# A change to a kernel

A Trainium2 kernel in raw Bass. Each change is traced through the code before it is run; then its result is given, and at the end why.

## The inputs

From the reference program:

~~~python
kernel_name = 'mk_vit_tower_d2_tok_img768_r4_a18938'
~~~

The reference program's inputs, by name, type and shape:

~~~text
x: float32 [64, 96, 96, 3]
L0_tok_gamma: float32 [3840]
L0_tok_beta: float32 [3840]
L0_tok_W: float32 [3840, 192]
L0_tok_b: float32 [192]
L0_attn_W_qkv: float32 [12, 16, 48]
L0_attn_b_qkv: float32 [12, 48]
L0_attn_W_out: float32 [192, 192]
L0_attn_b_out: float32 [192]
L0_ffn_qkv_w: float32 [192, 2304]
L0_ffn_qkv_b: float32 [2304]
L0_ffn_q_norm_w: float32 [64]
L0_ffn_q_norm_b: float32 [64]
L0_ffn_k_norm_w: float32 [64]
L0_ffn_k_norm_b: float32 [64]
L0_ffn_wg_w: float32 [192, 10]
L0_ffn_wg0_w: float32 [192, 2]
L0_ffn_wg1_w: float32 [192, 2]
L0_ffn_proj_w: float32 [768, 192]
L0_ffn_proj_b: float32 [192]
L1_attn_w_qkv: float32 [2304, 192]
L1_attn_w_out: float32 [192, 768]
L1_attn_b_out: float32 [192]
L1_attn_scale: float32 [12]
L1_ffn_w1: float32 [12, 192]
L1_ffn_w2: float32 [3072, 12]
L1_ffn_w_mfc: float32 [3072, 192]
L1_ffn_w_proj: float32 [192, 3072]
~~~

## The kernel

This version passes the check below. Parts that the changes do not touch are left out, as marked.

~~~python
from contextlib import ExitStack
import numpy as np
import concourse.bass as bass
from concourse import mybir
F32 = mybir.dt.float32
F32R = mybir.dt.float32r
BF16 = mybir.dt.bfloat16
U32 = mybir.dt.uint32
ALU = mybir.AluOpType
ACT = mybir.ActivationFunctionType
AX = mybir.AxisListType
IMAGES, SIDE, CHANNELS, PATCH = 64, 96, 3, 16
DIM, HEADS = 192, 12
# ... lines 14 to 16 left out
GT = GROUP_IMAGES * TOKENS
# ... lines 18 to 21 left out
GROUPS = 22
# ... lines 23 to 34 left out
GATES = 14
# ... lines 36 to 39 left out
def build_in(nc, ins, out, ctx):
# ... lines 41 to 65 left out
    v_bias = fixed("v_bias", [GT, 384])
# ... lines 67 to 71 left out
    QC = 2304 + GATES
# ... lines 73 to 80 left out
    bank = [ctx.enter_context(nc.psum_tensor(f"bank{i}", [128, 512], F32)) for i in range(8)]
    loaded = {n: sem("ld_" + n) for n in ("const", "wB", "small", "rawC", "rawD", "tokw", "tokx0", "tokx1",
                                            "ffn", "rawU", "wdn")}
    done = {n: sem("done_" + n) for n in ("A", "B", "C", "D", "E1", "E2")}
# ... lines 85 to 92 left out
    B = Attention("B", shared, weights=wB, qk_bias=qk_bias, v_bias=v_bias, wout=oB, bias=out_bias[0:1, 0, :],
# ... lines 94 to 101 left out
    def _(sp):
# ... lines 103 to 105 left out
        for dst, name in ((wB[:, :, :, :], "wB"), (qk_bias[:, :], "qk_bias"), (v_bias[:, :], "v_bias")):
# ... lines 107 to 113 left out
        phase_end(sp, "B")
# ... lines 115 to 121 left out
    def _(pe):
# ... lines 123 to 128 left out
        B.tensor(pe)
        phase_end(pe, "B")
# ... lines 131 to 140 left out
    def _(act):
# ... lines 142 to 145 left out
        B.scalar(act, beside=prep.scalar)
        phase_end(act, "B")
# ... lines 148 to 157 left out
    def _(dve):
# ... lines 159 to 165 left out
        B.vector(dve, beside=prep.vector)
        phase_end(dve, "B")
# ... lines 168 to 177 left out
    def _(pool):
# ... lines 179 to 181 left out
        phase_end(pool, "B")
# ... lines 183 to 189 left out
def phase_tokenizer(nc, ctx, sem, plan, bank, h, ident, ones, loaded, weights_at):
# ... lines 191 to 207 left out
    s_xn, s_T, s_Tev, s_out, s_h = (sem("A_" + n) for n in ("xn", "T", "Tev", "out", "h"))
# ... lines 209 to 230 left out
    def vector(dve):
# ... lines 232 to 257 left out
        def evacuate(c):
            for j in range(CHUNK_GROUPS):
                n = c * CHUNK_GROUPS + j
                dve.wait_ge(s_out, n + 1)
                dve.tensor_tensor(h[:, n, :], obank[n % 2][0:GT, 0:DIM], bias_bc[:, :], ALU.add).then_inc(s_h, 1)
        for k in range(SHIFTS):
            for t in range(KT):
# ... lines 265 to 267 left out
                else:
                    dve.wait_ge(s_w, (k - 1) * KT + t + 1)
                    dve.scalar_tensor_tensor(out=wtok[:, t, :], in0=w5[:, k, t, :], scalar=scale,
                                             in1=wtok[:, t, :], op0=ALU.mult, op1=ALU.add).then_inc(s_w, 1)
# ... lines 272 to 282 left out
    def scalar(act):
        for c in range(CHUNKS):
# ... lines 285 to 296 left out
            act.activation(sums[:, 4, :], sums[:, 3, :], ACT.Exp, scale=-0.5).then_inc(s_rstd, 1)
            for w in range(PER_SIDE):
                for q in range(3):
# ... lines 300 to 303 left out
                    act.copy(xT[:, 3 * q:3 * q + 3, :, w],
                             tbank[n % 4][0:GT, 0:3 * GT].rearrange("p (t n) -> p t n", t=3)).then_inc(s_Tev, 1)
    def gpsimd(pool):
        for c in range(CHUNKS):
            pool.wait_ge(s_rstd, c + 1)
            for w in range(PER_SIDE):
# ... lines 310 to 312 left out
                pool.tensor_scalar(as_window(xn[n % 3]), window(xraw[c % 2], w), sums[:, 1, w:w + 1],
                                   sums[:, 4, w:w + 1], ALU.add, ALU.mult).then_inc(s_xn, 1)
    def tensor(pe):
# ... lines 316 to 325 left out
        for c in range(CHUNKS):
            for w in range(PER_SIDE):
                m = c * PER_SIDE + w
                pe.wait_ge(s_xn, m + 1)
                for q in range(3):
# ... lines 331 to 333 left out
                    for t in range(3):
                        mm = pe.transpose(tbank[n % 4][0:GT, t * GT:(t + 1) * GT],
                                          xn[m % 3][:, (3 * q + t) * GT:(3 * q + t + 1) * GT], ident[0:GT, 0:GT])
                    mm.then_inc(s_T, 1)
            pe.wait_ge(s_Tev, 3 * PER_SIDE * (c + 1))
            for j in range(CHUNK_GROUPS):
# ... lines 340 to 343 left out
                for t in range(KT):
                    mm = pe.matmul(obank[n % 2][0:GT, 0:DIM],
                                   xT[:, t, rows * j:rows * (j + 1), :].rearrange("p a b -> p (a b)"),
                                   wtok[:, t, :], start=(t == 0), stop=(t == KT - 1))
                mm.then_inc(s_out, 1)
    p.load, p.vector, p.scalar, p.gpsimd, p.tensor = load, vector, scalar, gpsimd, tensor
    return p
def weight_prep(nc, sem, plan, loaded, splitC, splitD):
# ... lines 352 to 360 left out
    s_mean, s_centred, s_hi, s_lo, s_zero = (sem("W_" + n) for n in ("mean", "centred", "hi", "lo", "zero"))
# ... lines 362 to 374 left out
    def vector(dve, g):
# ... lines 376 to 378 left out
        t, lo, hi = centred[n]
        v = t[lo:hi, 0:1536].rearrange("p (a d) -> p a d", d=64)
        if g % 2 == 0:
            dve.wait_ge(loaded["rawC"], 80)
            dve.tensor_reduce(mean[lo:hi, n, :], v, AX.X, ALU.add).then_inc(s_mean, 1)
        else:
            dve.wait_ge(s_mean, n + 1)
            m = mean[lo:hi, n, :].unsqueeze(2).to_broadcast([hi - lo, 24, 64])
            dve.scalar_tensor_tensor(out=v, in0=m, scalar=-1.0 / 64, in1=v, op0=ALU.mult, op1=ALU.add)\
               .then_inc(s_centred, 1)
    def scalar(act, g):
        if g == 5:
            act.wait_ge(s_centred, 1)
            act.copy(splitC[0][:, :], raw0[:, :]).then_inc(s_hi, 1)
        if g == 7:
            act.wait_ge(s_centred, 2)
            act.copy(splitC[2][:, :], raw1[:, :]).then_inc(s_hi, 1)
        if g == 8:
            act.wait_ge(s_centred, 3)
            act.wait_ge(s_zero2, 1)
            act.copy(splitC[3][64:65, :], rawb[64:65, :]).then_inc(s_hi, 1)
        if g == 9:
            act.copy(splitC[3][96:97, :], rawb[96:97, :]).then_inc(s_hi, 1)
        if g == 15:
            act.wait_ge(loaded["rawD"], 48)
            act.copy(splitD[0][:, :], raw0[:, 0:QD]).then_inc(s_hi, 1)
        if g == 16:
            act.copy(splitD[2][:, :], raw1[:, 0:QD]).then_inc(s_hi, 1)
# ... lines 407 to 429 left out
def nth(g, per, k):
    return g * per + k + 1
def after(eng, s, count):
    if count > 0:
        eng.wait_ge(s, count)
def attention_buffers(plan, limit):
    class Buf:
        pass
    b = Buf()
    two = range(2)
    b.stats = [plan(f"t_stats{s}", [GT, 6]) for s in two]
    b.mv = [plan(f"t_mv{s}", [GT, 2]) for s in two]
    b.logv = [plan(f"t_logv{s}", [GT, 1]) for s in two]
    b.rstd = [plan(f"t_rstd{s}", [GT, 1]) for s in two]
    b.xf = [plan(f"t_xf{s}", [GT, 256]) for s in two]
    b.xb = [plan(f"t_xb{s}", [LO, 3, GT]) for s in two]
    b.xt = [plan(f"t_xt{s}", [128, 2, GT]) for s in two]
    b.xh = [plan(f"t_xh{s}", [128, 2, GT], F32R) for s in two]
# ... lines 448 to 460 stand in the diff
    b.rsum = plan("t_rsum", [GT, HEADS])
    b.rinv = plan("t_rinv", [GT, HEADS])
    b.gate = [plan(f"t_gate{s}", [GT, HEADS]) for s in two]
    b.g = [plan(f"t_g{s}", [GT, 16]) for s in two]
    b.g10 = [plan(f"t_g10{s}", [GT, 16]) for s in two]
    b.top = [plan(f"t_top{s}", [GT, 8]) for s in two]
    b.pick = [plan(f"t_pick{s}", [GT, 8]) for s in two]
    b.gone = [plan(f"t_gone{s}", [GT, 16]) for s in two]
    b.gs = [plan(f"t_gs{s}", [GT, 16]) for s in two]
    assert plan.at <= limit, (plan.at, limit)
    return b
class Attention:
    gate_ops = 19
    def __init__(self, kind, buf, weights, wout, bias, nc, sem, bank, h, ident, ones, owner, other,
                 qk_affine=None, head_scale=None, qk_bias=None, v_bias=None):
        self.kind, self.b, self.w, self.wout, self.bias = kind, buf, weights, wout, bias
        self.h, self.ident, self.ones, self.owner, self.other = h, ident, ones, owner, other
        self.qk_affine, self.head_scale, self.qk_bias, self.v_bias = qk_affine, head_scale, qk_bias, v_bias
        self.qbank, self.sbank, self.tbank = bank[0:2], bank[2:4], bank[4:6]
        self.pv = bank[6:8]
        small = kind == "B"
        self.rows = 32 if small else 64
        self.per_tile = 128 // self.rows
# ... lines 484 to 492 stand in the diff
        self.pv_split = [3] if small else [4, 2]
        names = ("stats mv log rstd xf T Tev xh xl Q Qev sq ss norm qn S max exp rinv rg pn PV PVev "
                 "O h gate_d gate_a init").split()
        absent = {"B": "xh xl sq ss norm qn rg gate_d gate_a", "C": "", "D": "rg gate_d gate_a"}[kind].split()
        self.s = {n: sem(f"{kind}_{n}") for n in names if n not in absent}
        self.xf_ops = 1 if small else 2
        self.inits = {"B": 1, "C": 11, "D": 1}[kind]
    def turned(self, what, g, n=0):
        return self.turns.index((what, g, n)) + 1 if g >= 0 else 0
    def turn_bank(self, what, g, n=0):
        return self.tbank[self.turns.index((what, g, n)) % 2]
    def head(self, m):
        c, n = divmod(m, 3)
        return c + 4 * n if self.per_tile == 4 else c % 2 + 2 * (n + 3 * (c // 2))
    def slot(self, hd):
        return [self.head(m) for m in range(HEADS)].index(hd)
    def head_rows(self, hd):
        lo = self.rows * (hd % self.per_tile)
        return lo, lo + self.rows
    def vector(self, dve, beside=None):
        s, b, kind = self.s, self.b, self.kind
# ... lines 514 to 518 left out
        def norm_apply(g):
# ... lines 520 to 522 left out
            after(dve, s["Tev"], self.turned("x", g - 2))
            dve.tensor_scalar(b.xf[k][:, 0:DIM], x, b.mv[k][:, 0:1], b.rstd[k][:, 0:1],
                              ALU.subtract, ALU.mult).then_inc(s["xf"], 1)
            if kind != "B":
                dve.tensor_scalar(b.xf[k][:, DIM:256], x[:, 128:DIM], b.mv[k][:, 0:1], b.rstd[k][:, 0:1],
                                  ALU.subtract, ALU.mult).then_inc(s["xf"], 1)
        def split_hi(g):
            k = g % 2
            after(dve, s["Tev"], self.turned("x", g))
            after(dve, s["Q"], nth(g - 2, self.q_per, self.q_per - 1))
            dve.tensor_copy(b.xh[k][:, :, :], b.xt[k][:, :, :]).then_inc(s["xh"], 1)
            dve.tensor_copy(b.xe[k][0:LO, :], b.xt[k][0:LO, 1, :]).then_inc(s["xh"], 1)
        def squares_sum(g, m):
# ... lines 536 to 538 left out
            if kind == "C":
                dve.tensor_reduce(b.ss[k][:, 12 * m:12 * m + 12], v.rearrange("p (a d) -> p a d", d=64),
                                  AX.X, ALU.add).then_inc(s["ss"], 1)
            else:
                dve.tensor_reduce(b.ss[k][:, 64 * m:64 * m + 64], v.rearrange("p (a d) -> p d a", d=64),
                                  AX.X, ALU.add).then_inc(s["ss"], 1)
# ... lines 545 to 547 left out
        def normalise(g, m):
            k = g % 2
            v = b.raw[k][:, 768 * m:768 * m + 768].rearrange("p (a d) -> p a d", d=64)
            if kind == "C":
                after(dve, s["norm"], nth(g, 4, 2 * m + 1))
                r = b.rn[k][:, 12 * m:12 * m + 12].unsqueeze(2).to_broadcast([GT, 12, 64])
            else:
                after(dve, s["norm"], nth(g, 8, 4 * m + 3))
                r = b.rn[k][:, 64 * m:64 * m + 64].unsqueeze(1).to_broadcast([GT, 12, 64])
            dve.tensor_tensor(v, v, r, ALU.mult).then_inc(s["qn"], 1)
        def row_max(g, c):
            after(dve, s["S"], nth(g, 4, c))
            dve.tensor_reduce(b.nmax[:, 3 * c:3 * c + 3],
                              self.sbank[c % 2][0:GT, 0:3 * GT].rearrange("p (a n) -> p a n", n=GT),
                              AX.X, ALU.max, negate=True).then_inc(s["max"], 1)
        def weigh(g, c):
            k = g % 2
            sl = slice(3 * c, 3 * c + 3)
            first = self.head(3 * c)
            heads = slice(first, first + 2 * self.per_tile + 1, self.per_tile)
            after(dve, s["exp"], nth(g, 12, 3 * c + 2))
            dve.reciprocal(b.rinv[:, sl], b.rsum[:, sl]).then_inc(s["rinv"], 1)
            after(dve, s["rinv"], nth(g, 4, c))
            if kind == "C":
                if c == 0:
                    after(dve, s["gate_d"], nth(g, self.gate_ops, self.gate_ops - 1))
# ... lines 574 to 580 stand in the diff
            x = self.h[:, g, :]
# ... lines 582 to 595 stand in the diff
                n[0] += 1
                if needed:
                    after(dve, s["gate_d"], nth(g, self.gate_ops, n[0] - 1))
            after(dve, s["Qev"], nth(g, self.q_per, 5))
            step(dve.tensor_reduce(gs[:, 0:1], logits[:, 0:10], AX.X, ALU.max), False)
            step(dve.tensor_reduce(gs[:, 1:3], pair(logits[:, 10:14]), AX.X, ALU.max))
            step(dve.tensor_scalar(gv[:, 0:10], logits[:, 0:10], gs[:, 0:1], None, ALU.subtract), False)
            step(dve.tensor_tensor(pair(gv[:, 10:14]), pair(logits[:, 10:14]),
                                   gs[:, 1:3].unsqueeze(2).to_broadcast([GT, 2, 2]), ALU.subtract))
            after(dve, s["gate_a"], nth(g, 1, 0))
            step(dve.tensor_reduce(gs[:, 0:1], gv[:, 0:10], AX.X, ALU.add), False)
            step(dve.tensor_reduce(gs[:, 1:3], pair(gv[:, 10:14]), AX.X, ALU.add))
            step(dve.reciprocal(gs[:, 3:6], gs[:, 0:3]))
            step(dve.tensor_scalar(g10[:, 0:10], gv[:, 0:10], gs[:, 3:4], None, ALU.mult), False)
            step(dve.tensor_tensor(pair(gv[:, 10:14]), pair(gv[:, 10:14]),
                                   gs[:, 4:6].unsqueeze(2).to_broadcast([GT, 2, 2]), ALU.mult))
            step(dve.max(b.top[k][:, :], g10[:, :]))
# ... lines 613 to 617 left out
            step(dve.tensor_reduce(gs[:, 6:7], gv[:, 0:10], AX.X, ALU.add))
# ... lines 619 to 623 left out
            assert n[0] == self.gate_ops
        if kind == "B":
# ... lines 626 to 645 left out
        norm_apply(1)
        if kind == "B":
            values_in(0)
        else:
            for n in range(2):
                split_hi(n)
            for m in range(2):
                squares_sum(0, m)
                normalise(0, m)
            if kind == "C":
                gates(0)
        for g in range(GROUPS):
            more, more2 = g + 1 < GROUPS, g + 2 < GROUPS
            row_max(g, 0)
            if more2:
                norm_apply(g + 2)
            row_max(g, 1)
# ... lines 663 to 687 stand in the diff
                beside(dve, g)
        residual(GROUPS - 1)
    def gpsimd(self, pool):
        s, b = self.s, self.b
        def squares(g, m):
            k = g % 2
            after(pool, s["Qev"], nth(g, self.q_per, 2 * m + 1))
            if self.kind == "C":
                after(pool, s["ss"], nth(g - 1, 2, m))
            else:
                after(pool, s["ss"], nth(g - 1, 4, 2 * m))
            if g == 0 or m == 1:
                after(pool, s["xl"], nth(min(g + 1, GROUPS - 1), 2, 1))
            v = b.raw[k][:, 768 * m:768 * m + 768]
            pool.tensor_tensor(b.sq[:, 768 * m:768 * m + 768], v, v, ALU.mult).then_inc(s["sq"], 1)
        def split_lo(g):
            k = g % 2
# ... lines 705 to 718 left out
        for g in range(GROUPS):
            if g + 1 < GROUPS:
                squares(g + 1, 0)
            if g + 2 < GROUPS:
                split_lo(g + 2)
            if g + 1 < GROUPS:
                squares(g + 1, 1)
    def scalar(self, act, beside=None):
        s, b, kind = self.s, self.b, self.kind
        def norm_root(g):
# ... lines 729 to 732 left out
            act.activation(b.rstd[k][:, :], b.logv[k][:, :], ACT.Exp, scale=-0.5).then_inc(s["rstd"], 1)
        def copy_x(g):
            k = g % 2
            after(act, s["T"], self.turned("x", g))
            t = self.turn_bank("x", g)
            if kind == "B":
                act.copy(b.xb[k][:, :, :], t[0:LO, 0:3 * GT].rearrange("p (a n) -> p a n", a=3)).then_inc(s["Tev"], 1)
            else:
                after(act, s["xl"], nth(g - 2, 2, 1))
                after(act, s["xh"], nth(g - 2, 2, 1))
                act.copy(b.xt[k][:, :, :], t[:, 0:2 * GT].rearrange("p (a n) -> p a n", a=2)).then_inc(s["Tev"], 1)
        def copy_chunk(g, c):
            k = g % 2
            after(act, s["Q"], nth(g, self.q_per, c))
            src = self.qbank[c % 2]
            if c < 4:
                if c == 0:
                    after(act, s["T"], self.turned("qk", g - 2, self.qk_uses - 1))
# ... lines 751 to 761 stand in the diff
                after(act, s["ss"], nth(g, 2, m))
                sl = slice(12 * m, 12 * m + 12)
                act.activation(b.lg[k][:, sl], b.ss[k][:, sl], ACT.Ln, bias=1e-5, scale=1.0 / 64).then_inc(s["norm"], 1)
                after(act, s["norm"], nth(g, 4, 2 * m))
                act.activation(b.rn[k][:, sl], b.lg[k][:, sl], ACT.Exp, scale=-0.5).then_inc(s["norm"], 1)
            else:
                after(act, s["ss"], nth(g, 4, 2 * m + 1))
                sl = slice(64 * m, 64 * m + 64)
                act.activation(b.lg[k][:, sl], b.ss[k][:, sl], ACT.Ln).then_inc(s["norm"], 1)
                after(act, s["norm"], nth(g, 8, 4 * m))
                act.activation(b.rn[k][:, sl], b.lg[k][:, sl], ACT.Exp, scale=0.5).then_inc(s["norm"], 1)
                after(act, s["norm"], nth(g, 8, 4 * m + 1))
                act.activation(b.lg[k][:, sl], b.rn[k][:, sl], ACT.Ln, bias=1e-8).then_inc(s["norm"], 1)
                after(act, s["norm"], nth(g, 8, 4 * m + 2))
                act.activation(b.rn[k][:, sl], b.lg[k][:, sl], ACT.Exp, scale=-0.5).then_inc(s["norm"], 1)
        def copy_qk(g, u):
            after(act, s["T"], self.turned("qk", g, u))
            if u == 0:
                after(act, s["S"], nth(g - 1, 4, 3))
            src = self.turn_bank("qk", g, u)[:, 0:3 * GT].rearrange("p (a n) -> p a n", a=3)
            dst = b.qkT[:, 3 * u:3 * u + 3, :]
            is_q = u < self.qk_uses // 2
            if kind == "B":
                for t in range(3):
                    ins = act.activation(dst[:, t, :], src[:, t, :], ACT.Identity,
                                         scale=float(DIM) ** -0.5 if is_q else 1.0,
                                         bias=self.qk_bias[:, 3 * u + t:3 * u + t + 1])
            elif kind == "C":
                n = 0 if is_q else 2
                ins = act.activation(dst, src, ACT.Identity, scale=self.qk_affine[:, n:n + 1],
                                     bias=self.qk_affine[:, n + 1:n + 2])
            elif is_q:
                for t in range(3):
                    ins = act.activation(dst[:, t, :], src[:, t, :], ACT.Copy,
                                         scale=self.head_scale[:, 6 + 3 * u + t:6 + 3 * u + t + 1])
            else:
                ins = act.copy(dst, src)
            ins.then_inc(s["Tev"], 1)
# ... lines 800 to 809 stand in the diff
            if c == 0:
                after(act, s["PV"], nth(g - 1, len(self.pv_split), len(self.pv_split) - 1))
            src = self.turn_bank("p", g, c)[0:GT, 0:4 * GT]
            act.copy(b.pT[:, 4 * c:4 * c + 4, :], src.rearrange("p (a n) -> p a n", a=4)).then_inc(s["Tev"], 1)
        def copy_o(g, n):
            w, t0 = self.pv_split[n], 4 * n
            after(act, s["PV"], nth(g, len(self.pv_split), n))
            if n == 0:
                after(act, s["O"], nth(g - 1, 1, 0))
            act.copy(b.oT[:, t0:t0 + w, :], self.pv[n][:, 0:w * GT].rearrange("p (a n) -> p a n", a=w))\
               .then_inc(s["PVev"], 1)
        def gate_exp(g):
            k = g % 2
            after(act, s["gate_d"], nth(g, self.gate_ops, 3))
            act.activation(b.g[k][:, 0:GATES], b.g[k][:, 0:GATES], ACT.Exp).then_inc(s["gate_a"], 1)
        act.wait_ge(s["init"], self.inits)
        for n in range(3):
            norm_root(n)
        for n in range(2):
            copy_x(n)
        if kind != "B":
            for c in range(6):
# ... lines 832 to 870 stand in the diff
                gate_exp(g + 1)
            if beside:
                beside(act, g)
    def tensor(self, pe):
        s, b, kind = self.s, self.b, self.kind
        I = self.ident
        def turn_x(g):
            k = g % 2
            t = self.turn_bank("x", g)
            after(pe, s["xf"], nth(g, self.xf_ops, self.xf_ops - 1))
            after(pe, s["Tev"], self.turned("x", g) - 2)
            w = 64 if kind == "B" else 128
            for n in range(3 if kind == "B" else 2):
                mm = pe.transpose(t[0:w, n * GT:(n + 1) * GT], b.xf[k][:, w * n:w * (n + 1)], I[0:GT, 0:GT])
            mm.then_inc(s["T"], 1)
        def project(g, c):
            k = g % 2
            dst = self.qbank[(self.q_per * g + c) % 2]
            after(pe, s["Qev"], nth(g, self.q_per, c) - 2)
            if kind == "B":
                after(pe, s["Tev"], self.turned("x", g))
                for t in range(3):
                    mm = pe.matmul(dst[0:GT, 128 * t:128 * t + 128], b.xb[k][:, t, :], self.w[:, t, 2, :],
                                   start=True, stop=True)
                mm.then_inc(s["Q"], 1)
                return
            if c == 0:
                after(pe, s["xh"], nth(g, 2, 1))
                after(pe, s["xl"], nth(g, 2, 1))
            n = 384 + (GATES if kind == "C" and c == 5 else 0)
            cols = slice(384 * c, 384 * c + n)
            o = dst[0:GT, 0:n]
            hi, lo, hi2, lo2 = self.w
            last = 97 if kind == "C" else LO
            pe.matmul(o, b.xh[k][:, 0, :], hi[:, cols], start=True, stop=False)
            pe.matmul(o, b.xh[k][:, 0, :], lo[:, cols], start=False, stop=False)
            pe.matmul(o, b.xl[k][:, :], hi[:, cols], start=False, stop=False)
            pe.matmul(o, b.xh[k][:, 1, :], hi2[:, cols], start=False, stop=False)
            pe.matmul(o, b.xe[k][0:last, :], lo2[:, cols], start=False, stop=True).then_inc(s["Q"], 1)
        def turn_qk(g, u):
            k = g % 2
            bank = self.turn_bank("qk", g, u)
            after(pe, s["Tev"], self.turned("qk", g, u) - 2)
            if kind == "B":
                after(pe, s["Tev"], self.turned("x", g))
            else:
                after(pe, s["qn"], nth(g, 2, u // 2))
            for n in range(3):
                o = bank[:, n * GT:(n + 1) * GT]
                if kind == "B":
                    mm = pe.matmul(o, self.w[:, n, u, :], b.xb[k][:, n, :], start=True, stop=True)
                else:
                    mm = pe.transpose(o, b.raw[k][:, 128 * (3 * u + n):128 * (3 * u + n + 1)], I[0:GT, 0:GT])
            mm.then_inc(s["T"], 1)
        def scores(g, c):
            o = self.sbank[c % 2]
            after(pe, s["exp"], nth(g, 12, 3 * c - 1) - 3)
            after(pe, s["Tev"], self.turned("qk", g, self.qk_uses - 1))
            lo, hi = self.head_rows(self.head(3 * c))
            pe.matmul(o[0:GT, 0:3 * GT], self.owner[lo:lo + GROUP_IMAGES, :], self.other[lo:lo + GROUP_IMAGES, :],
                      start=True, stop=True, skip_group_check=True)
            for n in range(3):
                t = self.head(3 * c + n) // self.per_tile
                mm = pe.matmul(o[0:GT, n * GT:(n + 1) * GT], b.qkT[lo:hi, t, :], b.qkT[lo:hi, self.tiles + t, :],
                               start=False, stop=True, skip_group_check=True)
            mm.then_inc(s["S"], 1)
        def turn_p(g, c):
            t = self.turn_bank("p", g, c)
# ... lines 939 to 957 stand in the diff
            after(pe, s["PVev"], nth(g, len(self.pv_split), len(self.pv_split) - 1))
            after(pe, s["h"], nth(g - 1, 1, 0))
            o = self.pv[1][0:GT, 256:256 + DIM]
            for t in range(self.tiles):
                pe.matmul(o, b.oT[:, t, :], self.wout[:, t, :], start=(t == 0), stop=False)
            pe.matmul(o, self.ones[0:1, 0:GT], self.bias, start=False, stop=True).then_inc(s["O"], 1)
        for n in range(2):
            turn_x(n)
        after(pe, s["init"], self.inits)
        for c in range(self.q_per):
# ... lines 968 to 1006 stand in the diff
    BITS = 30
    UNIT = 4
    UNITS = [UNIT] * (GROUPS // UNIT) + ([GROUPS % UNIT] if GROUPS % UNIT else [])
    def __init__(self, nc, sem, plan, bank, h, ident, ones, loaded, top):
        self.h, self.ident, self.bank, self.loaded = h, ident, bank, loaded
        two = range(2)
        self.stats = [plan(f"f_stats{s}", [GT, 6]) for s in two]
        self.mv = [plan(f"f_mv{s}", [GT, 2]) for s in two]
        self.logv = [plan(f"f_logv{s}", [GT, 1]) for s in two]
        self.rstd = [plan(f"f_rstd{s}", [GT, 1]) for s in two]
        self.xf = [plan(f"f_xf{s}", [GT, 256]) for s in two]
        self.xt = [plan(f"f_xt{s}", [128, 2, GT]) for s in two]
        self.xh = plan("f_xh", [128, 2, self.NT], F32R)
        self.xl = plan("f_xl", [128, self.NT], F32R)
        self.pooled = plan("f_pooled", [128, 2, self.NI])
        self.wu = [plan(f"f_wu{n}", [128 if n < 3 else LO, HID], F32R) for n in range(4)]
# ... lines 1023 to 1029 left out
        self.raw = [plan(f"f_raw{n}", [128, HID]) for n in two]
# ... lines 1031 to 1037 left out
        names = ("stats mv log rstd xf T Tev xh xl pool c1 c1s ck max nmax exp rsum rinv p init cand count step "
# ... lines 1039 to 1050 left out
    def vector_norm(self, dve):
# ... lines 1052 to 1057 left out
        def apply(g):
            k = g % 2
            dve.wait_ge(s["rstd"], g + 1)
            if g >= 2:
                dve.wait_ge(s["T"], g - 1)
# ... lines 1063 to 1066 left out
        def split(g):
# ... lines 1068 to 1070 left out
            dve.tensor_reduce(self.pooled[:, :, 3 * g:3 * g + 3],
                              self.xt[k][:, :, :].rearrange("p a (m n) -> p a m n", n=TOKENS), AX.X, ALU.add)\
# ... lines 1073 to 1076 left out
        for g in range(GROUPS):
            if g + 2 < GROUPS:
                stats(g + 2)
            if g + 1 < GROUPS:
                apply(g + 1)
            split(g)
    def scalar_norm(self, act):
        s = self.s
        for g in range(GROUPS + 1):
            if g < GROUPS:
# ... lines 1087 to 1090 left out
                act.activation(self.rstd[k][:, :], self.logv[k][:, :], ACT.Exp, scale=-0.5).then_inc(s["rstd"], 1)
            if g:
                m = g - 1
                act.wait_ge(s["T"], m + 1)
# ... lines 1095 to 1097 left out
                act.copy(self.xt[m % 2][:, :, :], self.bank[m % 2][:, 0:2 * GT].rearrange("p (a n) -> p a n", a=2))\
                   .then_inc(s["Tev"], 1)
        act.wait_ge(self.loaded["rawU"], 48)
        act.copy(self.wu[0][:, :], self.raw[0][:, :]).then_inc(s["whi"], 1)
        act.copy(self.wu[2][:, :], self.raw[1][:, :]).then_inc(s["whi"], 1)
    def gpsimd_norm(self, pool):
        s = self.s
        for g in range(GROUPS):
# ... lines 1106 to 1114 left out
        pool.wait_ge(s["xl"], 2 * GROUPS)
# ... lines 1116 to 1122 left out
    def tensor_norm(self, pe):
        s = self.s
        for g in range(GROUPS):
# ... lines 1126 to 1129 left out
            for a in range(2):
                mm = pe.transpose(self.bank[k][:, a * GT:(a + 1) * GT], self.xf[k][:, 128 * a:128 * (a + 1)],
                                  self.ident[0:GT, 0:GT])
            mm.then_inc(s["T"], 1)
    def tensor_select(self, pe):
# ... lines 1135 to 1143 left out
        for q in range(4):
            pe.wait_ge(s["mask"], 1)
            for n in range(6):
                t = 6 * q + n
                mm = pe.transpose(self.bank[q][:, n * NI:(n + 1) * NI], self.scan[:, 128 * t:128 * (t + 1)],
                                  self.ident[0:NI, 0:NI])
            mm.then_inc(s["mT"], 1)
    def scalar_select(self, act):
# ... lines 1152 to 1155 left out
        for c in range(HID // 512):
            act.activation(self.p[:, 512 * c:512 * c + 512], self.bank[c][0:NI, :], ACT.Exp, bias=sm[:, 6:7],
                           accum_out=sm[:, 8 + c:9 + c]).then_inc(s["exp"], 1)
        for q in range(4):
            act.wait_ge(s["mT"], q + 1)
            act.copy(self.maskT[:, 6 * q:6 * q + 6, :],
                     self.bank[q][:, 0:6 * NI].rearrange("p (a n) -> p a n", a=6)).then_inc(s["mTev"], 1)
    def vector_select(self, dve):
# ... lines 1164 to 1174 left out
        dve.tensor_reduce(sm[:, 14:15], sm[:, 8:14], AX.X, ALU.add).then_inc(s["rsum"], 1)
        dve.wait_ge(s["rsum"], 1)
        dve.reciprocal(sm[:, 15:16], sm[:, 14:15]).then_inc(s["rinv"], 1)
        dve.wait_ge(s["rinv"], 1)
# ... lines 1179 to 1181 left out
        for n in range(self.BITS):
            dve.tensor_tensor(cand, prefix, one_bit, ALU.bitwise_or).then_inc(s["cand"], 1)
            dve.wait_ge(s["cand"], n + 1)
            dve.tensor_scalar(self.eq[:, :], self.p[:, :], cand.bitcast(F32), None, ALU.is_ge, ALU.add,
# ... lines 1186 to 1194 left out
        dve.tensor_scalar(self.eq[:, :], self.p[:, :], threshold, None, ALU.is_gt, ALU.add,
                          accum_out=sm[:, 17:18]).then_inc(s["eq"], 1)
        dve.wait_ge(s["eq"], 1)
        dve.tensor_scalar(sm[:, 18:19], sm[:, 17:18], -1.0, float(TOPK), ALU.mult, ALU.add).then_inc(s["eq"], 1)
# ... lines 1199 to 1201 left out
        dve.tensor_tensor_scan(self.scan[:, :], self.eq[:, :], self.eq[:, :], 0.0, ALU.add, ALU.max)\
# ... lines 1203 to 1207 left out
        dve.scalar_tensor_tensor(out=self.scan[:, :], in0=self.p[:, :], scalar=threshold, in1=self.scan[:, :],
                                 op0=ALU.is_gt, op1=ALU.add).then_inc(s["mask"], 1)
# ... lines 1210 to 1215 left out
    def tensor_mlp(self, pe):
# ... lines 1217 to 1220 left out
        def up(m):
# ... lines 1222 to 1226 left out
            hi, lo, hi2, lo2 = self.wu
            pe.matmul(o, hi[:, f], self.xh[:, 0, cols], start=True, stop=False)
            pe.matmul(o, lo[:, f], self.xh[:, 0, cols], start=False, stop=False)
            pe.matmul(o, hi[:, f], self.xl[:, cols], start=False, stop=False)
            pe.matmul(o, hi2[:, f], self.xh[:, 1, cols], start=False, stop=False)
            pe.matmul(o, lo2[:, f], self.xh[0:LO, 1, cols], start=False, stop=True).then_inc(s["up"], 1)
        def down(m):
# ... lines 1234 to 1237 left out
            for j in range(n):
                o = self.bank[4 + 2 * (u % 2) + j // 2][0:GT, 256 * (j % 2):256 * (j % 2) + DIM]
                mm = pe.matmul(o, self.hid[m % 4][:, j * GT:(j + 1) * GT], self.wd[:, t, :],
                               start=(t == 0 and j % 2 == 0), stop=(t == HT - 1), skip_group_check=True)
            mm.then_inc(s["dn"], 1)
# ... lines 1243 to 1248 left out
    def vector_mlp(self, dve):
# ... lines 1250 to 1252 left out
        def finish(u, g0, n):
            dve.wait_ge(s["dn"], HT * (u + 1))
            for j in range(n):
                o = self.bank[4 + 2 * (u % 2) + j // 2][0:GT, 256 * (j % 2):256 * (j % 2) + DIM]
                dve.tensor_tensor(self.h[:, g0 + j, :], o, self.h[:, g0 + j, :], ALU.add).then_inc(s["h"], 1)
        late = None
        for m, (u, g0, n, t) in enumerate(order):
# ... lines 1260 to 1263 left out
            dve.scalar_tensor_tensor(
                out=self.hid[m % 4][:, 0:n * GT].rearrange("p (a n) -> p a n", n=TOKENS),
                in0=self.bank[m % 4][:, 0:n * GT].rearrange("p (a n) -> p a n", n=TOKENS), scalar=0.0,
                in1=self.maskT[:, t, i0:i0 + ni].unsqueeze(2).to_broadcast([128, ni, TOKENS]),
# ... lines 1268 to 1275 left out
    def store(self, sp, out, stored):
        flat = out.rearrange("b n d -> (b n) d")
        total = IMAGES * TOKENS
        for g in range(GROUPS):
# ... lines 1280 to 1282 left out
        sp.wait_ge(stored, 16 * GROUPS)
def Plan_at(plan, at):
    return type(plan)(at)
def layouts(x, L0_tok_gamma, L0_tok_beta, L0_tok_W, L0_tok_b, L0_attn_W_qkv, L0_attn_b_qkv, L0_attn_W_out,
# ... lines 1287 to 1291 left out
    A = {}
# ... lines 1293 to 1312 left out
    A["count"] = np.broadcast_to(np.repeat(n, CHANNELS, 1).reshape(1, WSIZE), (GT, WSIZE)).copy()
    w = np.zeros((4, 16, 3, 3, 4, 32), f)
    src = np.asarray(L0_attn_W_qkv).reshape(3, 4, 16, 3, 16)
    bias = np.zeros((3, 3, 4, 32), f)
    bias[..., :16] = np.asarray(L0_attn_b_qkv).reshape(3, 4, 3, 16).transpose(2, 0, 1, 3)
    for j in range(4):
        w[j, :, :, :, j, :16] = src[:, j].transpose(1, 0, 2, 3)
    A["wB"] = w.reshape(LO, 3, 3, 128)
    A["qk_bias"] = np.ascontiguousarray(bias[:2].reshape(6, 128).T)
    A["v_bias"] = np.tile(bias[2].reshape(1, 384), (GT, 1))
    o = np.zeros((HEADS, 32, DIM), f)
    o[:, :16] = np.asarray(L0_attn_W_out).reshape(HEADS, 16, DIM)
    A["oB"] = np.ascontiguousarray(o.reshape(3, 128, DIM).transpose(1, 0, 2))
    wc = np.zeros((DIM + 1, 2304 + GATES), f)
# ... lines 1327 to 1335 left out
    A["wD"] = np.ascontiguousarray(np.asarray(L1_attn_w_qkv).T)
    A["oD"] = np.ascontiguousarray(np.asarray(L1_attn_w_out).T.reshape(6, 128, DIM).transpose(1, 0, 2))
    sc = np.repeat(np.asarray(L1_attn_scale).reshape(6, 2), 64, 1).T
    A["head_scale"] = np.ascontiguousarray(np.concatenate([sc, np.ones((128, 6), f)], 1))
    A["out_bias"] = np.stack([np.asarray(L0_attn_b_out), np.asarray(L0_ffn_proj_b), np.asarray(L1_attn_b_out)])[None]
    A["w1"] = np.ascontiguousarray(np.asarray(L1_ffn_w1).T)
    A["w2"] = np.ascontiguousarray(np.asarray(L1_ffn_w2).T)
    A["w_mfc"] = np.ascontiguousarray(np.asarray(L1_ffn_w_mfc).T)
    A["w_proj"] = np.ascontiguousarray(np.asarray(L1_ffn_w_proj).T.reshape(HT, 128, DIM).transpose(1, 0, 2))
# ... lines 1345 to 1361 left out
~~~

## The check

Each version is built for the chip and then run in the instruction-level simulator with its race detector on. The run must end, and the outputs must be finite and agree with the reference within bounds. A version can fail by a data race, a semaphore race, a deadlock, NaN or inf, wrong values, a read of memory that it has not written, or a refusal by the build. The simulator fills memory that was never written with NaN and refuses most reads of bytes that still belong to an earlier tile.

## Change 1, to the kernel above

~~~diff
--- before.py
+++ after.py
@@ -448,13 +448,13 @@
     b.xl = [plan(f"t_xl{s}", [128, GT], F32R) for s in two]
     b.xe = [plan(f"t_xe{s}", [97, GT], F32R) for s in two]
     b.raw = [plan(f"t_raw{s}", [GT, 1536]) for s in two]
-    b.v = [plan(f"t_v{s}", [GT, 768 + GATES]) for s in two]
+    b.v = [plan(f"t_v{s}", [GT, 768 + GATES]) for s in range(3)]
     b.sq = plan("t_sq", [GT, 1536])
     b.ss = [plan(f"t_ss{s}", [GT, 128]) for s in two]
     b.lg = [plan(f"t_lg{s}", [GT, 128]) for s in two]
     b.rn = [plan(f"t_rn{s}", [GT, 128]) for s in two]
     b.qkT = plan("t_qkT", [128, 12, GT])
-    b.p = plan("t_p", [GT, HEADS, GT])
+    b.p = [plan(f"t_p{s}", [GT, HEADS, GT]) for s in two]
     b.pT = plan("t_pT", [GT, HEADS, GT])
     b.oT = plan("t_oT", [128, 6, GT])
     b.nmax = plan("t_nmax", [GT, HEADS])
@@ -484,9 +484,9 @@
         self.tiles = HEADS // self.per_tile
         self.qk_uses = 2 if small else 4
         self.turns = [("x", 0, 0), ("x", 1, 0)] + [("qk", 0, u) for u in range(self.qk_uses)]
-        for g in range(GROUPS):
+        for g in range(GROUPS + 1):
+            self.turns += [("p", g - 1, c) for c in range(3)] if g else []
             self.turns += [("x", g + 2, 0)] if g + 2 < GROUPS else []
-            self.turns += [("p", g, c) for c in range(3)]
             self.turns += [("qk", g + 1, u) for u in range(self.qk_uses)] if g + 1 < GROUPS else []
         self.vd = 32 if small else 64
         self.q_per = 1 if small else 6
@@ -574,7 +574,8 @@
                 dve.tensor_tensor(b.rinv[:, sl], b.rinv[:, sl], b.gate[k][:, heads], ALU.mult)\
                    .then_inc(s["rg"], 1)
                 after(dve, s["rg"], nth(g, 4, c))
-            dve.tensor_tensor(b.p[:, sl, :], b.p[:, sl, :], b.rinv[:, sl].unsqueeze(2).to_broadcast([GT, 3, GT]),
+            p = b.p[k][:, sl, :]
+            dve.tensor_tensor(p, p, b.rinv[:, sl].unsqueeze(2).to_broadcast([GT, 3, GT]),
                               ALU.mult).then_inc(s["pn"], 1)
         def residual(g):
             after(dve, s["O"], nth(g, 1, 0))
@@ -582,14 +583,14 @@
             dve.tensor_tensor(x, self.pv[1][0:GT, 256:256 + DIM], x, ALU.add).then_inc(s["h"], 1)
         def values_in(g):
             after(dve, s["Q"], nth(g, 1, 0))
-            after(dve, s["PV"], nth(g - 2, 1, 0))
-            dve.tensor_tensor(b.v[g % 2][:, 0:384], self.qbank[g % 2][0:GT, 0:384], self.v_bias[:, :], ALU.add)\
+            after(dve, s["PV"], nth(g - 3, 1, 0))
+            dve.tensor_tensor(b.v[g % 3][:, 0:384], self.qbank[g % 2][0:GT, 0:384], self.v_bias[:, :], ALU.add)\
                .then_inc(s["Qev"], 1)
         def gates(g):
             k = g % 2
             n = [0]
             gv, gs, g10 = b.g[k], b.gs[k], b.g10[k]
-            logits = b.v[k][:, 768:768 + GATES]
+            logits = b.v[g % 3][:, 768:768 + GATES]
             pair = lambda t: t.rearrange("p (a c) -> p a c", c=2)
             def step(instruction, needed=True):
                 instruction.then_inc(s["gate_d"], 1)
@@ -663,25 +664,25 @@
             if kind != "B" and more:
                 squares_sum(g + 1, 0)
             weigh(g, 0)
-            if g:
-                residual(g - 1)
-            if kind != "B" and more2:
-                split_hi(g + 2)
             row_max(g, 2)
             if kind != "B" and more:
                 normalise(g + 1, 0)
+            if kind != "B" and more2:
+                split_hi(g + 2)
             weigh(g, 1)
             if kind != "B" and more:
                 squares_sum(g + 1, 1)
-            row_max(g, 3)
             if kind == "B" and more:
                 values_in(g + 1)
+            row_max(g, 3)
             weigh(g, 2)
-            weigh(g, 3)
             if kind != "B" and more:
                 normalise(g + 1, 1)
+            weigh(g, 3)
             if g + 3 < GROUPS:
                 norm_stats(g + 3)
+            if g:
+                residual(g - 1)
             if kind == "C" and more:
                 gates(g + 1)
             if beside:
@@ -751,11 +752,11 @@
                 act.copy(b.raw[k][:, 384 * c:384 * c + 384], src[0:GT, 0:384]).then_inc(s["Qev"], 1)
             else:
                 if c == 4:
-                    after(act, s["PV"], nth(g - 2, 2, 1))
+                    after(act, s["PV"], nth(g - 3, 2, 1))
                     if kind == "C":
-                        after(act, s["gate_d"], nth(g - 2, self.gate_ops, self.gate_ops - 1))
+                        after(act, s["gate_d"], nth(g - 3, self.gate_ops, self.gate_ops - 1))
                 w = 384 + (GATES if kind == "C" and c == 5 else 0)
-                act.copy(b.v[k][:, 384 * (c - 4):384 * (c - 4) + w], src[0:GT, 0:w]).then_inc(s["Qev"], 1)
+                act.copy(b.v[g % 3][:, 384 * (c - 4):384 * (c - 4) + w], src[0:GT, 0:w]).then_inc(s["Qev"], 1)
         def roots(g, m):
             k = g % 2
             if kind == "C":
@@ -800,10 +801,10 @@
         def exps(g, c):
             after(act, s["max"], nth(g, 4, c))
             if c == 0:
-                after(act, s["T"], self.turned("p", g - 1, 2))
+                after(act, s["T"], self.turned("p", g - 2, 2))
             for n in range(3):
                 m = 3 * c + n
-                act.activation(b.p[:, m, :], self.sbank[c % 2][0:GT, n * GT:(n + 1) * GT], ACT.Exp,
+                act.activation(b.p[g % 2][:, m, :], self.sbank[c % 2][0:GT, n * GT:(n + 1) * GT], ACT.Exp,
                                bias=b.nmax[:, m:m + 1], accum_out=b.rsum[:, m:m + 1]).then_inc(s["exp"], 1)
         def copy_p(g, c):
             after(act, s["T"], self.turned("p", g, c))
@@ -832,39 +833,48 @@
                 copy_chunk(0, c)
                 if c in (3, 5):
                     roots(0, (c - 3) // 2)
-        for u in range(self.qk_uses):
-            copy_qk(0, u)
         if kind == "C":
             gate_exp(0)
-        for g in range(GROUPS):
+        for g in range(GROUPS + 1):
+            this, before = g < GROUPS, g > 0
             chunks = kind != "B" and g + 1 < GROUPS
+            if this:
+                for u in range(self.qk_uses):
+                    copy_qk(g, u)
             if chunks:
                 copy_chunk(g + 1, 0)
+            if before:
+                copy_p(g - 1, 0)
+            if chunks:
                 copy_chunk(g + 1, 1)
-            exps(g, 0)
+            if this:
+                exps(g, 0)
+            if before:
+                copy_p(g - 1, 1)
+            if this:
+                exps(g, 1)
+            if before:
+                copy_p(g - 1, 2)
+            if chunks:
+                copy_chunk(g + 1, 2)
+                copy_chunk(g + 1, 3)
             if g + 2 < GROUPS:
                 copy_x(g + 2)
+            if this:
+                exps(g, 2)
             if chunks:
-                copy_chunk(g + 1, 2)
-            exps(g, 1)
+                roots(g + 1, 0)
+            if before:
+                copy_o(g - 1, 0)
             if chunks:
-                copy_chunk(g + 1, 3)
-                roots(g + 1, 0)
                 copy_chunk(g + 1, 4)
-            exps(g, 2)
+            if this:
+                exps(g, 3)
+            if before and len(self.pv_split) > 1:
+                copy_o(g - 1, 1)
             if chunks:
                 copy_chunk(g + 1, 5)
-            copy_p(g, 0)
-            exps(g, 3)
-            copy_p(g, 1)
-            if chunks:
                 roots(g + 1, 1)
-            copy_p(g, 2)
-            if g + 1 < GROUPS:
-                for u in range(self.qk_uses):
-                    copy_qk(g + 1, u)
-            for n in range(len(self.pv_split)):
-                copy_o(g, n)
             if g + 3 < GROUPS:
                 norm_root(g + 3)
             if kind == "C" and g + 1 < GROUPS:
@@ -939,19 +949,21 @@
             after(pe, s["Tev"], self.turned("p", g, c) - 2)
             after(pe, s["pn"], nth(g, 4, c + 1))
             for n in range(4):
-                mm = pe.transpose(t[0:GT, n * GT:(n + 1) * GT], b.p[:, 4 * c + n, :], I[0:GT, 0:GT])
+                mm = pe.transpose(t[0:GT, n * GT:(n + 1) * GT], b.p[g % 2][:, 4 * c + n, :], I[0:GT, 0:GT])
             mm.then_inc(s["T"], 1)
         def values(g, n):
             k = g % 2
             per = len(self.pv_split)
             after(pe, s["PVev"], nth(g - 1, per, n))
+            if n == 1:
+                after(pe, s["h"], nth(g - 1, 1, 0))
             after(pe, s["Tev"], self.turned("p", g, 2))
             after(pe, s["Qev"], nth(g, self.q_per, self.q_per - 1))
             for t in range(self.pv_split[n]):
                 for j in range(self.per_tile):
                     hd = (4 * n + t) * self.per_tile + j
                     lo, hi = self.head_rows(hd)
-                    mm = pe.matmul(self.pv[n][lo:hi, t * GT:(t + 1) * GT], b.v[k][:, self.vd * hd:self.vd * (hd + 1)],
+                    mm = pe.matmul(self.pv[n][lo:hi, t * GT:(t + 1) * GT], b.v[g % 3][:, self.vd * hd:self.vd * (hd + 1)],
                                    b.pT[:, self.slot(hd), :], start=True, stop=True)
             mm.then_inc(s["PV"], 1)
         def output(g):
@@ -968,39 +980,47 @@
             project(0, c)
         for u in range(self.qk_uses):
             turn_qk(0, u)
-        for g in range(GROUPS):
-            more = g + 1 < GROUPS
+        for g in range(GROUPS + 1):
+            this, before, more = g < GROUPS, g > 0, g + 1 < GROUPS
             chunks = kind != "B" and more
             if chunks:
                 project(g + 1, 0)
+            if before:
+                turn_p(g - 1, 0)
+            if chunks:
                 project(g + 1, 1)
-            scores(g, 0)
-            scores(g, 1)
+            if this:
+                scores(g, 0)
+            if before:
+                turn_p(g - 1, 1)
+            if this:
+                scores(g, 1)
+            if before:
+                turn_p(g - 1, 2)
+            if chunks:
+                project(g + 1, 2)
+                project(g + 1, 3)
+            if kind == "B" and more:
+                project(g + 1, 0)
             if g + 2 < GROUPS:
                 turn_x(g + 2)
-            if chunks:
-                project(g + 1, 2)
-            if g:
-                output(g - 1)
-            if chunks:
-                project(g + 1, 3)
-            scores(g, 2)
+            if this:
+                scores(g, 2)
+            if before:
+                values(g - 1, 0)
             if chunks:
                 project(g + 1, 4)
-            scores(g, 3)
+            if this:
+                scores(g, 3)
+            if before and len(self.pv_split) > 1:
+                values(g - 1, 1)
             if chunks:
                 project(g + 1, 5)
-            turn_p(g, 0)
-            if kind == "B" and more:
-                project(g + 1, 0)
-            turn_p(g, 1)
-            turn_p(g, 2)
+            if before:
+                output(g - 1)
             if more:
                 for u in range(self.qk_uses):
                     turn_qk(g + 1, u)
-            for n in range(len(self.pv_split)):
-                values(g, n)
-        output(GROUPS - 1)
 class FeedForward:
     NT = GROUPS * GT
     NI = GROUPS * GROUP_IMAGES
~~~

### Trace

1. Hunks in order.
- Buffers: `b.v` becomes three, `b.p` becomes two.
- `turns`: `p` of group g-1 now precedes `x` of g+2 and `qk` of g+1, over GROUPS+1 trips.
- DVE helpers: `weigh` uses `b.p[k]`; `values_in` and `gates` use `b.v[g % 3]`, with PV waited at g-3.
- DVE loop: `residual(g-1)` moves to the end; `split_hi`, `values_in`, `row_max(g,3)` and `normalise` move.
- ACT helpers: `copy_chunk` waits at g-3; `exps` uses `b.p[g % 2]` and waits T at g-2.
- ACT loop: 23 trips; `copy_qk(g)` opens each; `copy_p` and `copy_o` lag one group.
- PE: `turn_p`, `values` and `output` lag one group; `values` with n == 1 gains an `h` wait.

2. Is the turn numbering equal to both issue orders? For B, `turns` is x0 x1 qk(0,0) qk(0,1), x2 qk(1,0) qk(1,1), p(0,0..2) x3 qk(2,·), and so on. PE issues turn_x(0), turn_x(1), turn_qk(0); trip 0 gives turn_x(2), turn_qk(1); trip 1 gives turn_p(0,0..2), turn_x(3), turn_qk(2). ACT evacuates x0 x1, then trip 0 copy_qk(0), copy_x(2); trip 1 copy_qk(1), copy_p(0,·), copy_x(3). All three agree. At the end, trip 21 has p(20) alone and trip 22 has p(21). Each PE turn waits `Tev` at its number minus 2, so the former user of that tbank is evacuated.

3. `b.p` has two buffers. `exps(g,0)` waits `self.turned("p", g - 2, 2)`; for g = 0 and 1 that is 0. For g = 2, slot 0 was last read by turn_p(0,2), whose T is that count, and the in-place `weigh(0)` precedes it through `pn`. The WAR is closed.

4. `rsum`, `rinv` and `nmax` remain single while the T wait is weaker. Can `exps(g,c)` overwrite `rsum` before `reciprocal(g-1,c)` has read it? `exps(g,c)` waits `max` of (g,c). DVE issues that row_max after weigh(g-1), where `after(dve, s["rinv"], nth(g, 4, c))` has already waited for the reciprocal to finish. Ordered.

`rinv`: reciprocal(g,0) overwrites what the multiply of (g-1,0) read. It waits for `exp` of (g,2), issued by ACT after copy_p(g-1,0), hence after T of turn_p(g-1,0), which waited pn of (g-1,1). For c = 1 and 2, copy_p(g-1,1) and copy_p(g-1,2) stand ahead of the exps in the same way; for c = 3 all pn are met. The order is a chain of waits, not queue order alone.

`nmax`: weigh(g-1,3) has waited all 12 exps of g-1 before DVE reaches row_max(g,0). Closed.

5. `b.v` rotates by three. Trip g of ACT writes v of g+1 at `copy_chunk(g+1, 4)`, waiting PV at nth(g-2,2,1), issued in PE trip g-1. With g = 2, slot 0 held group 0, and values(0,1) ran in trip 1. Logits in the slot are guarded by `gate_d` at g-3. For B, values_in(g+1) waits PV of g-2, the same trip distance. The readers `values` and `gates` both use g % 3 and wait Qev of their own group, so the third buffer is written before it is read.

6. `pT` and `oT` remain single. copy_p(g-1,0) waits PV of g-2, and copy_o(g-1,0) waits O of g-2; both were issued in PE trip g-1. `values(g-1,·)` waits Tev of p(g-1,2).

7. Could `pv[1]` be hit while in use, since residual is later now? It holds values n = 1 in columns 0 to 215 and output in 256 to 447, one bank. Its readers are copy_o on ACT and residual on DVE. The Trainium skill's PSUM page calls any two engines in one bank and quadrant a collision, even at disjoint columns. values(g-1,1) waits PVev of (g-2,1) and the new `after(pe, s["h"], nth(g - 1, 1, 0))`, here h of g-2. output(g-1) waits PVev of (g-1,1) and h of g-2. In B values uses `pv[0]` only. The exposed pair is closed by the added line.

8. sbank and qbank. scores(g,0) waits 12g-3 exps, covering exps(g-1,2), the last reader of bank 0; scores(g,2) waits 12g+3. project(g+1,0) waits Qev at the count less 2, so the same bank's chunk has left; for B that is values_in(g-1).

9. Deadlock, kind C, middle trip.
- PE: P0 tp0 P1 S0 tp1 S1 tp2 P2 P3 x S2 V0 P4 S3 V1 P5 O qk.
- ACT: qk c0 p0 c1 E0 p1 E1 p2 c2 c3 x E2 r0 o0 c4 E3 o1 c5 r1 root gate.
- DVE: m0 apply m1 sum0 w0 m2 norm0 split w1 sum1 m3 w2 norm1 w3 stats residual gates.

tp0 needs copy_qk(g,2) and an old pn. P2 and P3 need c0 and c1. x needs apply, behind m0 alone. E2 needs m2, behind sum0 (Pool after c1), w0 (E0) and S2 (E0). norm0 needs r0, behind E2, whose m2 precedes norm0 on DVE. E3 needs m3, behind norm0, split and sum1, all of whose inputs ACT issues before E3; S3 needs only E1 and V0. P5 needs c3. O needs o1, after E3. norm1 needs r1, after c5. V1 needs residual(g-2), in DVE trip g-1. residual(g-1) needs O, and gates(g+1) needs c5; gate_exp answers it. No cycle.

10. First and last trips. gate_exp(0) now precedes copy_qk(0) on ACT; gates(0) needs Qev and normalise(0), not qk copies, while turn_qk(0,2) merely waits. In trip 22 PE runs turn_p(21), values and output, ACT runs copy_p and copy_o, and DVE's final `residual(GROUPS - 1)` takes O. For B, values_in(g+1) needs project(g+1,0), which needs copy_x of the previous trip, so nothing circles.

11. ACT now also calls `beside(act, 22)`. Visible branches test g == 5 to 16 and do nothing for 22; lines 407 on are left out, so the remainder is open.

12. `split_hi(g+2)` sits after normalise(g+1,0). Its Q(g,5) and Tev x(g+2) are met before; Pool's split_lo follows and squares(g+1,1) after it, ahead of sum1. The waits inside split_lo are left out.

13. Space. With 3 images of 36 tokens GT is 108: `b.p` adds 5184 bytes and `b.v` 3128, together 8312. The limit and the fixed allocations are partly left out, so no total can be formed. The `plan.at <= limit` assertion remains a risk. Engines and memories of the operands are unchanged.

14. No fault was met in the printed lines. The riskiest new access is values n = 1 into `pv[1]` beside the delayed residual, closed by the new wait on `s["h"]`; next is `rsum`, closed by the max and rinv waits. The residual doubts are the space limit and the extra `beside` call. The forecast is a pass.

Verdict before the run: it passes the check (chance of passing: 80 in 100).

### Result

The version passed the check.

## Why change 1 passed

A near version failed with a data race:

~~~text
PsumBankConflict: PSUM bank conflict (core 0): PE WRITE(bank7) and the earlier DVE READ(bank7) both use PSUM bank 7, partitions 0-31, and nothing orders them: the earlier instruction is DVE instruction #1529 and engine PE is only synchronized with DVE instructions through #1528.
Prior Instruction I-17851 : DVE TensorTensor wait:S[C_O]>=21 out=[dt.float32@h_49_set+3840:[[4608, 108], [1, 192]]] in=[dt.float32@bank7_set+256:[[512, 108], [1, 192]], dt.float32@h_49_set+3840:[[4608, 108], [1, 192]]] op=AluOpType.add  update:S[C_h]++1
[cut]
~~~

From that version to this one:

~~~diff
--- before.py
+++ after.py
@@ -956,4 +956,6 @@
             per = len(self.pv_split)
             after(pe, s["PVev"], nth(g - 1, per, n))
+            if n == 1:
+                after(pe, s["h"], nth(g - 1, 1, 0))
             after(pe, s["Tev"], self.turned("p", g, 2))
             after(pe, s["Qev"], nth(g, self.q_per, self.q_per - 1))
~~~

The weak place is `pv[1]` (bank 7). `values(g, 1)` writes columns 0 to 215 and `residual` reads columns 256 to 447. The PSUM page's rule is that two engines in one bank and quadrant collide even at disjoint columns.

Before the change, `residual(g-1)` preceded `weigh(g, 1)` on DVE, so the `pn` waits in `turn_p(g, ·)` covered it ahead of `values(g, 1)`. The change puts `residual(g - 1)` after `weigh(g, 3)`, so `pn` no longer reaches it. In trips up to 21, `scores(g, 3)` precedes `values(g-1, 1)`. Its exps depend on `row_max(g, 1)`, which DVE issues after `residual(g-2)`. In trip 22 `this` is false and no scores run.

The near version lacks the two added lines. Its message shows the DVE add waiting `S[C_O]>=21` and reading `h` at +3840 = 20 × 192, so it is `residual(20)`, #1529. PE is synchronized only through #1528, likely the last multiply of `weigh(21, 3)`. The PE writer is cut from the message; likely it is `values(21, 1)`, since `output(21)` has its own `h` wait. The passing version makes `values(21, 1)` wait `h` >= 21, which `residual(20)` supplies.

On a chip. No chip run of this version is shown, and a pass in the simulator leaves that open.

The trace in hindsight. Step 7 decided it: it named the bank shared by `values` n = 1 and the delayed residual, and the closing line `after(pe, s["h"], nth(g - 1, 1, 0))`. No step that carries the verdict is found false. Step 1's "`copy_qk(g)` opens each" does not hold for trip 22, where `this` is false, and step 9's "S3 needs only E1 and V0" leaves out P4, which stands between V0 and S3 on PE and needs c2; ACT issues c2 before E3, so no cycle arises. Recounted: 216 columns, 12g-3 and 12g+3 exps, 5184 + 3128 = 8312 bytes. Step 7 did not run the last trip, the only one where no scores order the pair. Steps 11, 12 and 13 left doubts on unprinted lines: `beside(act, 22)`, the waits in `split_lo`, and the `plan.at <= limit` assertion. The pass settles all three for the build and simulator.

To carry over. When a software pipeline delays a PSUM reader past the instruction whose semaphore used to cover it, check every writer of that bank, at other columns too, for its own wait. Check the drain trip separately, where skipped work removes incidental ordering.
